# Transformer block with adaptive modulation, causal attention and top-two expert routing

A Trainium2 kernel in Tile, and a series of changes to it. Each change is traced through the code, then its result is given.

The kernel walks over the heads of four batches: it projects queries, keys and values, forms causal softmax weights, turns them through a DRAM buffer, and mixes them with the values on TensorE, whose order is fixed by `manual_schedule`. After a batch's attention, `down` and `route` pick two experts per token, `place` computes row numbers, and `bring` scatters the tokens into zeroed DRAM tables. `all_ffn` then steps through 20 hidden chunks for each batch, with a `PLAN` and a list of running generators feeding loads, gathers and output work between chunks. Tiles come from tagged pools in SBUF and PSUM, so tiles of one tag share a fixed number of slots. Data dependences are tracked by the framework, while `issue_after` and `pool_order` add issue-order edges on one engine.

## The inputs

The reference program's inputs, by name, type and shape:

~~~text
L0_attn_x: float32 [4, 512, 256]
L0_attn_W_K: float32 [16, 128, 256]
L0_attn_W_Q: float32 [16, 128, 256]
L0_attn_W_V: float32 [16, 128, 256]
L0_attn_W_O: float32 [256, 2048]
L0_ffn_down_w: float32 [256, 128]
L0_ffn_down_b: float32 [128]
L0_ffn_up_w: float32 [128, 256]
L0_ffn_up_b: float32 [256]
L0_ffn_router_w: float32 [256, 8]
L0_ffn_router_b: float32 [8]
L0_ffn_shared_w1: float32 [128, 128]
L0_ffn_shared_b1: float32 [128]
L0_ffn_shared_w2: float32 [128, 128]
L0_ffn_shared_b2: float32 [128]
L0_ffn_core_w: float32 [256, 256]
L0_ffn_core_b: float32 [256]
L0_ffn_e0_w1: float32 [128, 128]
L0_ffn_e0_b1: float32 [128]
L0_ffn_e0_w2: float32 [128, 128]
L0_ffn_e0_b2: float32 [128]
L0_ffn_e1_w1: float32 [128, 256]
L0_ffn_e1_b1: float32 [256]
L0_ffn_e1_w2: float32 [256, 128]
L0_ffn_e1_b2: float32 [128]
L0_ffn_e2_w1: float32 [128, 384]
L0_ffn_e2_b1: float32 [384]
L0_ffn_e2_w2: float32 [384, 128]
L0_ffn_e2_b2: float32 [128]
L0_ffn_e3_w1: float32 [128, 512]
L0_ffn_e3_b1: float32 [512]
L0_ffn_e3_w2: float32 [512, 128]
L0_ffn_e3_b2: float32 [128]
L0_ffn_e4_w1: float32 [128, 128]
L0_ffn_e4_b1: float32 [128]
L0_ffn_e4_w2: float32 [128, 128]
L0_ffn_e4_b2: float32 [128]
L0_ffn_e5_w1: float32 [128, 256]
L0_ffn_e5_b1: float32 [256]
L0_ffn_e5_w2: float32 [256, 128]
L0_ffn_e5_b2: float32 [128]
L0_ffn_e6_w1: float32 [128, 384]
L0_ffn_e6_b1: float32 [384]
L0_ffn_e6_w2: float32 [384, 128]
L0_ffn_e6_b2: float32 [128]
L0_ffn_e7_w1: float32 [128, 512]
L0_ffn_e7_b1: float32 [512]
L0_ffn_e7_w2: float32 [512, 128]
L0_ffn_e7_b2: float32 [128]
L0_c: float32 [4, 256]
L0_wmod: float32 [256, 1536]
~~~

## The kernel

This version passes the check below. Parts that the changes do not touch are left out, as marked.

~~~python
from contextlib import ExitStack
from itertools import chain
import numpy as np
import concourse.bass as bass
import concourse.tile as tile
from concourse import mybir
from concourse.bass import ts
from concourse.masks import make_causal_mask, make_identity
from concourse._compat import with_exitstack
F32 = mybir.dt.float32
F32R = mybir.dt.float32r
I32 = mybir.dt.int32
AF = mybir.ActivationFunctionType
ALU = mybir.AluOpType
AX = mybir.AxisListType
PSUM = bass.MemoryType.PSUM
P = 128
B, S, D = 4, 512, 256
H, DH = 16, 128
NT = S // P
DC = D // P
HG = 4
NG = H // HG
L = 128
HID = (128, 256, 384, 512, 128, 256, 384, 512)
E = len(HID)
NCH = sum(HID) // P
COST_LAMBDA = 1e-07
LN_EPS = 1e-05
SCALE = 1.0 / DH**0.5
MASKED = -1e10
BIG = 3e38
ORDER = (3, 2, 0, 6, 4, 5, 1, 7)
PLACE = tuple(sum(HID[:e]) // P + c for e in ORDER for c in range(HID[e] // P))
# ... lines 35 to 43 left out
UNITS = {
# ... lines 45 to 51 left out
DOWN_AT = (2 * NCH + 8) * P
C_B1, C_B2, C_DOWN = 0, NCH + 1, NCH + 1 + E + 1
C_END = C_DOWN + 1
R_ROUTER, R_COST, R_DESC = 2 * D, 2 * D + E, 2 * D + 2 * E
R_END = R_DESC + E
E_AT = (256, 0, 384, 768)
E_STEP = 384
E_END = 1280
R = 32
NB = P // R
PAIR_AT = (0, 4, 7, 9)
PAIRS = 10
X = PAIRS * R
X_LAST = PAIR_AT[NT - 1] * R
LAG = 3
FFN_LAG = 3
PLACES = 256
WARM = 14
FIRST_UNITS = (
# ... lines 71 to 76 left out
LOAD_AT = {
# ... lines 78 to 83 left out
ZERO_AT = 22
# ... lines 85 to 99 left out
):
    nc = tc.nc
    const = ctx.enter_context(tc.tile_pool(name="const", bufs=1))
    work = ctx.enter_context(tc.tile_pool(name="work", bufs=2))
    small = ctx.enter_context(tc.tile_pool(name="small", bufs=2))
    psum = ctx.enter_context(tc.tile_pool(name="psum", bufs=2, space=PSUM))
    dram = ctx.enter_context(tc.tile_pool(name="dram", bufs=1, space=bass.MemoryType.DRAM))
# ... lines 107 to 111 left out
    def f32(a: bass.AP) -> bass.AP:
        return a.bitcast(F32)
    def rest(eng, lo, full, hi):
        return eng.tensor_tensor(lo, full, f32(hi), ALU.subtract)
    ctx.enter_context(tc.manual_schedule(engines={mybir.EngineType.PE}))
    xs = []
    for b in range(B):
        xs.append(const.tile([P, NT, D], F32, tag=f"x{b}", name=f"x{b}"))
# ... lines 120 to 127 left out
    ct = const.tile([P, C_END], F32, tag="cols", name="cols")
    nc.scalar.dma_start(ct, cols)
    b1 = ct[:, C_B1:C_B2]
    cT = const.tile([P, DC, B], F32, tag="cT", name="cT")
# ... lines 132 to 134 left out
    def load_wm(n: int):
        for c in range(DC):
            tag = ("zh", "zl")[c]
            wm[n, c] = work.tile([P, 512], F32, tag=tag, name=f"wmod_{n}_{c}", bufs=3)
            nc.sync.dma_start(wm[n, c], wmod[ts(c, P), ts(n, 512)])
    def load_runs(to: bass.AP, src: list):
        at = 0
        for a in src:
# ... lines 143 to 145 left out
    def stage_unit(src, nm: str):
        st = work.tile([P, 512], F32, tag="stage", name=f"st_{nm}")
        recent_dma[0] = nc.sync.dma_start(st, src).ins
        return st
    def load_unit(src, nm: str, early: bool = False, by=nc.gpsimd):
        return part_unit(stage_unit(src, nm), nm, early, by)
    def part_unit(st, nm: str, early: bool, by=nc.gpsimd):
        u = const.tile([P, 2, 512], F32R, tag="wu", name=nm, bufs=10)
        hi, lo = u[:, 0], u[:, 1]
        if early:
            nc.scalar.copy(hi, st)
        else:
            nc.gpsimd.tensor_scalar(hi, st, 1.0, 1.0, ALU.mult, ALU.mult)
        if by is not None:
            rest(by, lo, st, hi)
        return hi, lo
# ... lines 162 to 168 left out
    def load_wf(u: str):
        wf_u[u] = const.tile([P, 8 * P], F32, tag="wu", name=f"wf_{u}", bufs=10)
# ... lines 171 to 181 left out
    def stage_first():
        if first_units:
            nm, i, n, place = first_units.pop(0)
            units, src = {"wqk": (wqk_u, wqk), "wv": (wv_u, wv), "wo": (wo_u, wo)}[nm]
            first_staged.append((n, place, units, i, f"{nm}{i}", stage_unit(src[i], f"{nm}{i}")))
    def part_first(n: int, place: int):
        while first_staged and first_staged[0][:2] == (n, place):
            _, _, units, i, nm, st = first_staged.pop(0)
# ... lines 190 to 192 left out
    rt = const.tile([P, R_END - R_ROUTER], F32, tag="rows", name="rows")
    nc.sync.dma_start(rt, rows[R_ROUTER:].partition_broadcast(P))
    router_w = const.tile([P, DC, E], F32, tag="router", name="router")
# ... lines 196 to 198 left out
    minus_half = const.tile([P, NT], F32, tag="minus_half", name="minus_half")
    nc.gpsimd.memset(minus_half, -0.5)
    ident = const.tile([P, P], F32, tag="ident", name="ident")
    make_identity(nc, ident)
    mask = const.tile([P, NT, P], F32, tag="mask", name="mask")
# ... lines 204 to 210 left out
    def keep_warm(n: int, tag: str):
        pw = psum.tile([P, P], F32, tag=tag, name=f"pw_{tag}", bufs=1)
# ... lines 213 to 215 left out
    sc_e = small.tile([P, DC, B], F32, bufs=1, tag="silu_e", name="sc_e")
    sc = small.tile([P, DC, B], F32, bufs=1, tag="silu", name="sc")
    def mod_w(c: int, f: int, n: int) -> bass.AP:
        return wm[f // 512, c][:, f % 512 : f % 512 + n]
    modT = const.tile([P, 8, B], F32, tag="modT", name="modT")
# ... lines 221 to 234 left out
    gates_d = dram.tile([B, 2, D], F32, tag="gates", name="gates_d")
    GATES = B * 2 * DC
    def second_modulation():
        pt = psum.tile([P, 8, B], F32, tag="pj", name="pt_mod_1", bufs=3)
# ... lines 239 to 241 left out
        sgn, mag, g = (
            small.tile([P, GATES], F32, bufs=1, tag=f"gate_{k}", name=f"g_{k}") for k in "smg"
# ... lines 244 to 252 left out
    def store_gates():
        pg = psum.tile([GATES, P], F32, tag="pj", name="pg", bufs=3)
        nc.tensor.transpose(pg, gates_at[0], ident)
        rows_g = work.tile([GATES, P], F32, tag="tmp", name="g_rows")
        nc.vector.tensor_copy(rows_g, pg)
        nc.sync.dma_start(gates_d.rearrange("b i (c p) -> (b i c) p", p=P), rows_g)
    def gate_rows(b: int, which: int):
        t = const.tile([P, D], F32, tag=f"gate{b}", name=f"gate_{b}_{which}")
        nc.sync.dma_start(t, gates_d[b, which].partition_broadcast(P))
        return t
    def normed(b: int, which: int):
        st = small.tile([P, NT, 6], F32, tag="st", name=f"st_{b}_{which}")
        mv = small.tile([P, NT, 2], F32, tag="mv", name=f"mv_{b}_{which}")
# ... lines 266 to 271 left out
        rstd = small.tile([P, NT], F32, tag="rstd", name=f"rstd_{b}_{which}")
# ... lines 273 to 276 left out
        xn = xns[b, which] = work.tile([P, DC, NT, P], F32, tag="xn", name=f"xn_{b}_{which}", bufs=1)
# ... lines 278 to 292 left out
    def modulated(b: int, which: int):
        xn = xns[b, which]
        if which:
            h2[b] = const.tile([P, DC, S], F32, tag=f"hTh{b}", name=f"h2_{b}")
        else:
            hi = const.tile([P, DC, S], F32R, tag=f"hTh{b}", name=f"hTh_{b}")
            lo = const.tile([P, DC, S], F32R, tag=f"hTl{b}", name=f"hTl_{b}")
            hT[b] = hi, lo
        whole = []
        def turn(c: int):
            ptr = psum.tile([P, S], F32, tag="pj", name=f"ptn_{b}_{which}_{c}", bufs=3)
            for t in range(NT):
                nc.tensor.transpose(ptr[:, ts(t, P)], xn[:, c, t, :], ident)
            whole.append(ptr)
# ... lines 307 to 325 left out
    vs: dict[tuple[int, int], tuple] = {}
    def all_of(f, *args):
        for _ in f(*args):
            pass
# ... lines 330 to 333 left out
    def values(b: int, pr: int, u: int):
        hh, hl = hT[b]
        if u == 0:
            vs[b, pr] = (
                work.tile([P, NT - 1, 2 * DH], F32R, tag="vh", name=f"vh_{b}_{pr}", bufs=3),
                work.tile([P, NT - 1, 2 * DH], F32R, tag="vl", name=f"vl_{b}_{pr}", bufs=3),
                work.tile([P, 2 * DH], F32, tag="vf", name=f"vf_{b}_{pr}", bufs=3),
            )
        vh, vl, vf = vs[b, pr]
        pv = psum.tile([P, 2, 2 * DH], F32, tag="pj", name=f"pv_{b}_{pr}_{u}", bufs=3)
        for t in range(2):
            tok = ts(2 * u + t, P)
            for c in range(DC):
                mm3(
                    pv[:, t, :],
                    (hh[:, c, tok], hl[:, c, tok]),
                    part(wv_u[pr], c * 2 * DH, 2 * DH),
                    c == 0,
                    c == DC - 1,
                )
        n = 2 if u == 0 else 1
        s = slice(2 * u, 2 * u + n)
        nc.scalar.copy(vh[:, s, :], pv[:, :n, :])
        rest(nc.vector, vl[:, s, :], pv[:, :n, :], vh[:, s, :])
        if u:
            nc.scalar.copy(vf, pv[:, 1, :])
    def project(b: int, h: int, w: int):
        hh, hl = hT[b]
        nm = "qk"[w]
        pp = psum.tile([P, S], F32, tag="pj", name=f"p{nm}_{b}_{h}", bufs=3)
# ... lines 364 to 372 left out
    def projected(b: int, h: int, w: int, pp):
        nm = "qk"[w]
        f = 0 if w else P
        first = work.tile([P, P], F32, tag=f"{nm}f", name=f"{nm}f_{b}_{h}")
        hi = work.tile([P, S - f], F32R, tag=f"{nm}h", name=f"{nm}h_{b}_{h}")
        lo = work.tile([P, S - f], F32R, tag=f"{nm}l", name=f"{nm}l_{b}_{h}")
# ... lines 379 to 382 left out
    def weights(b: int, h: int, q, k):
        e = work.tile([P, E_END], F32, tag="e", name=f"e_{b}_{h}")
        nm = small.tile([P, NT], F32, tag="nmax", name=f"nmax_{b}_{h}", bufs=4)
        tot = small.tile([P, NT], F32, tag="tot", name=f"tot_{b}_{h}", bufs=4)
        inv = small.tile([P, NT], F32, tag="inv", name=f"inv_{b}_{h}", bufs=4)
        for t in range(NT):
            n = (t + 1) * P
            ps = psum.tile([P, S], F32, tag="sc", name=f"ps_{b}_{h}_{t}")
# ... lines 391 to 413 left out
    def turned(b: int, h: int, e):
        tb = work.tile([P, NB, X], F32, tag="T", name=f"T_{b}_{h}")
# ... lines 416 to 426 left out
        moved = dram.tile([NB, R, NB, X], F32, tag="moved", name=f"moved_{b}_{h}")
        for a in range(NB):
            nc.sync.dma_start(
                moved[:, :, a, :].rearrange("i s x -> s i x"), tb[a * R : (a + 1) * R]
            )
        aT = work.tile([P, NB, X], F32, tag="aT", name=f"aT_{b}_{h}", bufs=3)
        nc.sync.dma_start(aT, moved.rearrange("i s a x -> (i s) a x"))
        return aT
    def parted(b: int, h: int, aT):
        hi = work.tile([P, NB, X_LAST], F32R, tag="aTh", name=f"aTh_{b}_{h}")
        full = aT[:, :, :X_LAST]
        nc.scalar.copy(hi, full)
        lo = full.bitcast(F32R)
        if last_heads:
            rest(nc.vector, lo, full, hi)
        else:
            rest(nc.gpsimd, lo, full, hi)
        return hi, lo, aT[:, :, X_LAST:]
    def mixed(b: int, h: int, aT):
        hi, lo, last = aT
        vh, vl, vf = vs[b, h // 2]
        d = ts(h % 2, DH)
        pz = psum.tile([P, NB, NT, R], F32, tag="av", name=f"pz_{b}_{h}", bufs=1)
        for c in range(NT - 1):
            s = slice(PAIR_AT[c] * R, PAIR_AT[c + 1] * R)
            mm3(pz[:, :, c:, :], (vh[:, c, d], vl[:, c, d]), (hi[:, :, s], lo[:, :, s]), c == 0, False)
        nc.tensor.matmul(pz[:, :, NT - 1, :], lhsT=vf[:, d], rhs=last, start=False, stop=True)
        zh = work.tile([P, S], F32R, tag="zh", name=f"zh_{b}_{h}", bufs=3)
        zl = work.tile([P, S], F32R, tag="zl", name=f"zl_{b}_{h}", bufs=3)
        by_block = "p (t a r) -> p a t r"
        recent["z"] = nc.scalar.copy(zh.rearrange(by_block, a=NB, r=R), pz).ins
        recent["zl"] = rest(
            nc.vector,
            zl.rearrange(by_block, a=NB, r=R),
            pz,
            zh.rearrange(by_block, a=NB, r=R),
        ).ins
        return zh, zl
    pool_order: list = []
    in_order: list = []
    last_heads: list = []
    def on_pool(f, *args):
        with ExitStack() as behind:
            for ins in pool_order:
                behind.enter_context(tc.issue_after(ins))
            done_last = f(*args).ins
        if in_order:
            pool_order[:] = [done_last]
    def pair(a: bass.AP) -> bass.AP:
        return a.unsqueeze(1).to_broadcast([P, 2, a.shape[-1]])
    outs: dict[tuple[int, int], list] = {}
    def project_out(b: int, h: int, z):
        g, j = h // HG, h % HG
        if j == 0:
            outs[b, g] = [
                psum.tile([P, 2, D], F32, tag=f"po{u}", name=f"po_{b}_{g}_{u}", bufs=1)
                for u in range(NT // 2)
            ]
        for u, po in enumerate(outs[b, g]):
# ... lines 486 to 494 left out
            if j == HG - 1:
                tmp = work.tile([P, 2, D], F32, tag="tmp", name=f"tmp_{b}_{g}_{u}")
# ... lines 497 to 505 left out
    def per_tile(a: bass.AP, n: int = NT) -> bass.AP:
        return a.unsqueeze(1).to_broadcast([P, n, a.shape[-1]])
    dtok: dict[int, bass.AP] = {}
    logits: dict[int, bass.AP] = {}
    def down(b: int, also: str = ""):
        dtok[b] = work.tile([P, NT, L], F32, tag="spread", name=f"dtok_{b}{also}", bufs=1)
        lg = logits[b] = small.tile([P, NT, E], F32, tag="r_lg", name=f"r_lg_{b}{also}", bufs=2)
        for u in range(NT // 2):
            pd = psum.tile([P, 2, L + E], F32, tag="pj", name=f"pd_{b}_{u}{also}", bufs=3)
            for t in range(2):
                for c in range(DC):
                    nc.tensor.matmul(
                        pd[:, t, :],
                        lhsT=h2[b][:, c, ts(2 * u + t, P)],
                        rhs=dr[:, c, :],
                        start=c == 0 and t == 0,
                        stop=c == DC - 1 and t == 1,
                    )
            two = slice(2 * u, 2 * u + 2)
            nc.vector.tensor_tensor(lg[:, two, :], pd[:, :, L:], per_tile(rbias, 2), ALU.add)
            nc.vector.tensor_tensor(dtok[b][:, two, :], pd[:, :, :L], per_tile(dbias, 2), ALU.add)
            yield
    def route(b: int):
        def t2(nm):
            return small.tile([P, NT], F32, tag=f"r_{nm}", name=f"r_{nm}_{b}", bufs=2)
        def t3(nm):
            return small.tile([P, NT, E], F32, tag=f"r_{nm}", name=f"r_{nm}_{b}", bufs=2)
        lg, s = logits[b], t3("s")
        m, sm, f, g2 = (t2(nm) for nm in ("m", "sm", "f", "g2"))
        hot = hot2[b] = small.tile([P, 2, NT, E], F32, tag="hot", name=f"hot_{b}", bufs=2)
        g = gates2[b] = small.tile([P, 2, NT], F32, tag="g", name=f"g_{b}", bufs=B)
        g1 = g[:, 0]
        def top(to):
            nc.vector.tensor_reduce(m, lg, AX.X, ALU.max)
            nc.vector.tensor_tensor(lg, lg, per_token(m), ALU.subtract)
            yield
            nc.vector.scalar_tensor_tensor(s, lg, 0.0, per_tile(desc), op0=ALU.is_ge, op1=ALU.mult)
            nc.vector.tensor_reduce(f, s, AX.X, ALU.max)
            yield
            nc.vector.tensor_tensor(to, s, per_token(f), ALU.is_equal)
        def from_tanh(to, spare):
            nc.vector.tensor_scalar(spare, to, -1.0, 1.0, ALU.mult, ALU.add)
            nc.vector.reciprocal(spare, spare)
            yield
            nc.vector.scalar_tensor_tensor(to, to, 1.0, spare, op0=ALU.add, op1=ALU.mult)
        yield from top(hot[:, 0])
        ex = t3("ex")
        half = t3("half")
        nc.vector.tensor_scalar(half, lg, 0.5, None, ALU.mult)
        yield
        nc.vector.scalar_tensor_tensor(lg, hot[:, 0], -BIG, lg, op0=ALU.mult, op1=ALU.add)
        yield from top(hot[:, 1])
        mn = mine[b] = small.tile([P, NT, E], F32, tag="mine", name=f"mine_{b}", bufs=2)
        nc.vector.tensor_tensor(mn, hot[:, 0], hot[:, 1], ALU.add)
        yield "mine"
        nc.scalar.activation(ex, half, AF.Tanh)
        nc.scalar.activation(g1, m, AF.Tanh, scale=0.5)
        yield
        yield from from_tanh(ex, s)
        nc.vector.tensor_reduce(sm, ex, AX.X, ALU.add)
        yield
        nc.vector.reciprocal(sm, sm)
        yield from from_tanh(g1, g2)
        yield
        nc.vector.scalar_tensor_tensor(g1, g1, 1.0, sm, op0=ALU.subtract, op1=ALU.mult)
        yield
        yield
        yield
        nc.scalar.activation(g1, g1, AF.Tanh, scale=-0.5)
        yield
        yield
        nc.vector.tensor_scalar(g[:, 1], g1, -0.5, 0.5, ALU.mult, ALU.add)
        nc.vector.tensor_scalar(g1, g1, 0.5, 0.5, ALU.mult, ALU.add)
    tri = const.tile([P, P], F32, tag="tri", name="tri")
    one = const.tile([P, 1], F32, tag="one", name="one")
    ones = one.to_broadcast([P, P])
    over = const.tile([P, B], F32, tag="over", name="over")
    table = [dram.tile([E * S, L], F32, tag=f"table{b}", name=f"table{b}") for b in range(B)]
    given = [dram.tile([E * S, L], F32, tag=f"given{b}", name=f"given{b}") for b in range(B)]
    def order_constants():
# ... lines 586 to 596 left out
        pb = psum.tile([P, L], F32, tag="pj", name="pdb", bufs=3)
# ... lines 598 to 605 left out
    HALF = E * PLACES
    ZERO_ROWS = 6
    def clear(a: bass.AP, at: int, half: int = 0, src=mask):
        n = min(ZERO_ROWS, HALF // P - at)
        rows_t = a[half * HALF : (half + 1) * HALF, :].rearrange("(p r) l -> p r l", p=P)
        nc.sync.dma_start(
            rows_t[:, at : at + n, :].rearrange("p (a r) l -> p a (r l)", a=2),
            src[:, : n // 2, :]
            .rearrange("p r l -> p (r l)")
            .unsqueeze(1)
            .to_broadcast([P, 2, n // 2 * L]),
        )
    dF: dict[int, bass.AP] = {}
    def turn_hidden(b: int, to, also: str = ""):
        pt = psum.tile([P, S], F32, tag="pj", name=f"ptk_{b}{also}", bufs=3)
        for t in range(NT):
            nc.tensor.transpose(pt[:, ts(t, P)], dtok[b][:, t, :], ident)
        dF[b] = to
        nc.scalar.copy(to, pt)
    HIDDEN_TAG = ("vh", "vl")
    def hidden_tile(b: int):
        return work.tile([P, S], F32, tag=HIDDEN_TAG[b % 2], name=f"dF_{b}", bufs=3)
    def place(b: int):
        pp = psum.tile([P, NT, E], F32, tag="pj", name=f"pp_{b}", bufs=3)
        mn = mine[b]
        nc.tensor.matmul(pp, lhsT=tri, rhs=mn, start=True, stop=False)
        for t in range(NT - 1):
            n = NT - 1 - t
            nc.tensor.matmul(
                pp[:, t + 1 :, :],
                lhsT=ones,
                rhs=mn[:, t : t + 1, :].to_broadcast([P, n, E]),
                start=False,
                stop=t == NT - 2,
            )
        pos = small.tile([P, NT, E], F32, tag="r_half", name=f"pos_{b}", bufs=2)
        nc.vector.tensor_scalar(
            pos, pp, float(PLACES), float((E - 1) * PLACES), ALU.is_ge, ALU.mult
        )
        nc.vector.tensor_tensor(pos, pos, pp, ALU.add)
        yield
        nc.vector.tensor_tensor(pos, pos, per_tile(first_place), ALU.add)
        at = hot2[b]
        nc.vector.tensor_tensor(at, at, pos.unsqueeze(1).to_broadcast([P, 2, NT, E]), ALU.mult)
        yield
        at_sum = small.tile([P, 2, NT], F32, tag="at_sum", name=f"at_sum_{b}", bufs=2)
        nc.vector.tensor_reduce(at_sum, at, AX.X, ALU.add)
        places[b] = small.tile([P, 2 * NT], I32, tag="places", name=f"places_{b}", bufs=B)
        nc.vector.tensor_copy(places[b], at_sum.rearrange("p k t -> p (k t)"))
        most = small.tile([P, E], F32, tag="most", name=f"most_{b}", bufs=2)
        nc.vector.tensor_tensor(most, pp[:, NT - 1, :], mn[:, NT - 1, :], ALU.add)
        nc.vector.tensor_reduce(over[:, b : b + 1], most, AX.X, ALU.max)
        yield
    at_rows: set = set()
    def bring(b: int):
        brought: list = []
        for t in range(NT):
            for k in range(2):
                with ExitStack() as behind:
                    for ins in pool_order:
                        behind.enter_context(tc.issue_after(ins))
                    sent = nc.gpsimd.indirect_dma_start(
                        table[b][:, :],
                        bass.IndirectOffsetOnAxis(
                            ap=places[b][:, k * NT + t : k * NT + t + 1], axis=0
                        ),
                        dtok[b][:, t, :],
                        None,
                    ).ins
                for other in brought:
                    tc.declare_no_dep(sent, other, reason="no two tokens have the same row")
                brought.append(sent)
        if in_order:
            pool_order[:] = brought
        at_rows.add(b)
        yield
    def w1(i: int):
        return wf_u["first0" if i < 8 else "first1" if i < 16 else "mixed"][:, ts(i % 8, P)]
    def w2(i: int):
        u, at = ("second0", i) if i < 8 else ("second1", i - 8) if i < 16 else ("mixed", i - 12)
        return wf_u[u][:, ts(at, P)]
    cvec = const.tile([P, 1], F32, tag="cvec", name="cvec")
    CHUNKS = [(e, c, HID[e] // P) for e in ORDER for c in range(HID[e] // P)]
    rest_state: dict[str, bass.AP] = {}
    def constant():
        gb = rest_state["gb"] = small.tile([P, NCH], F32, tag="gb", name="gb", bufs=1)
        nc.scalar.activation(gb, b1[:, :NCH], AF.Gelu)
        total = rest_state["b2"] = small.tile([P, 1], F32, tag="b2s", name="b2s", bufs=1)
        nc.vector.tensor_reduce(total, ct[:, C_B2 : C_B2 + E], AX.X, ALU.add)
        nc.vector.scalar_tensor_tensor(
            total, ct[:, C_B2 + E : C_B2 + E + 1], 0.1, total, op0=ALU.mult, op1=ALU.add
        )
        w = wf_u["core"][:, 7 * P :]
        nc.vector.tensor_scalar(w, w, 0.1, None, ALU.mult)
    def idle_rows(half: int):
        if half == 0:
            rest_state["idle"] = work.tile([P, E, L], F32, tag="e", name="idle")
        pi = psum.tile([P, E // 2, L], F32, tag="pj", name=f"pi_{half}", bufs=3)
# ... lines 704 to 715 left out
    def idle_sum():
        row = work.tile([P, L], F32, tag="tmp", name="idle_row")
        nc.vector.tensor_reduce(
            row, rest_state["idle"].rearrange("p e l -> p l e"), AX.X, ALU.add
        )
        rest_state["row"] = row
    def idle_column():
        row = rest_state["row"]
        pc = psum.tile([P, 1], F32, tag="pj", name="pc", bufs=3)
        nc.tensor.matmul(pc, lhsT=row, rhs=ident[:, :1], start=True, stop=True)
        nc.vector.tensor_tensor(cvec, rest_state["b2"], pc, ALU.add)
    def output_bias():
        out_b = work.tile([P, 2, D], F32, tag="tmp", name="out_b")
        nc.sync.dma_start(
            out_b.rearrange("p k d -> p (k d)"), rows[:R_ROUTER].partition_broadcast(P)
        )
        obias = const.tile([P, D], F32, tag="mask", name="obias")
        nc.vector.tensor_tensor(obias, out_b[:, 0, :], out_b[:, 1, :], ALU.add)
        return obias
    class Experts:
# ... lines 736 to 740 left out
        def rows(self, t: bass.AP, i: int):
            at = self.at * E + 2 * i * PLACES
            return t[at : at + 2 * PLACES, :]
        def get(self, i: int):
            tag = "stage" if self.b == 0 and i < 2 else "kh"
            got = self.got[i] = work.tile([P, 2 * PLACES], F32, tag=tag, name=f"got_{self.nm}_{i}")
            assert self.b in at_rows
            rows_t = self.rows(table[self.b], i)
            for a in range(NB):
                nc.sync.dma_start(
                    got[a * R : (a + 1) * R].rearrange("r (j l) -> r j l", l=R),
                    rows_t[:, a * R : (a + 1) * R].rearrange("(j r) l -> r j l", r=R),
                )
        def turn(self, i: int, by_gelu: bool = True):
            full = self.ready[i] = work.tile(
                [P, 2 * PLACES], F32, tag="kl", name=f"full_{self.nm}_{i}"
            )
            nc.vector.transpose(full, self.got[i])
            if self.b == 0 and by_gelu:
                nc.scalar.activation(full, full, AF.Gelu)
        def second(self, k: int, hid, acc):
# ... lines 762 to 774 left out
            y = work.tile([P, 2, tiles, L], F32, tag="stage", name=f"y_{self.nm}_{i}")
# ... lines 776 to 787 left out
    class Chunks:
# ... lines 789 to 792 left out
        def first(self, m, k: int, narrow: bool = False):
# ... lines 794 to 796 left out
            ph = psum.tile(
# ... lines 798 to 810 left out
            hid = work.tile([P, PLACES], F32, tag=("qh", "ql")[self.at % 2], name=f"hid_{m.nm}_{k}")
# ... lines 812 to 814 left out
        def second(self):
            m, k, hid = self.going.pop(0)
            e, c, n = CHUNKS[k]
            if c == 0 and ORDER.index(e) % 2 == 0:
                tag = "pj" if self.accs == 0 else ACC[self.accs % 2]
                self.acc = psum.tile(
                    [P, S], F32, tag=tag, name=f"acc_{m.nm}_{e}", bufs=3 if tag == "pj" else 1
                )
                self.accs += 1
            m.second(k, hid, self.acc)
    ACC = ("po0", "po1")
    experts = [Experts(b) for b in range(B)]
    shared_act: dict[int, bass.AP] = {}
    def shared(b: int, also: str = ""):
        ph = psum.tile([P, S], F32, tag="pj", name=f"ph_shared_{b}{also}", bufs=3)
        nc.tensor.matmul(ph, lhsT=wf_u["core"][:, 6 * P : 7 * P], rhs=dF[b], start=True, stop=True)
        act = shared_act[b] = work.tile(
# ... lines 832 to 837 left out
    def take(b: int, also: str = ""):
        y = taken[b] = work.tile([P, 2, NT, L], F32, tag="aT", name=f"taken_{b}{also}", bufs=3)
        for t in range(NT):
            for k in range(2):
                on_pool(
                    nc.gpsimd.indirect_dma_start,
                    y[:, k, t, :],
                    None,
                    given[b][:, :],
                    bass.IndirectOffsetOnAxis(ap=places[b][:, k * NT + t : k * NT + t + 1], axis=0),
                )
            yield
    def gated(b: int):
        y, g = taken[b], gates2[b]
        for t in range(NT):
            nc.scalar.activation(y[:, 0, t, :], y[:, 0, t, :], AF.Copy, scale=g[:, 0, t : t + 1])
            nc.vector.scalar_tensor_tensor(
                y[:, 0, t, :],
                y[:, 1, t, :],
                g[:, 1, t : t + 1],
                y[:, 0, t, :],
                op0=ALU.mult,
                op1=ALU.add,
            )
            yield
    sums: dict[int, bass.AP] = {}
    def combine(b: int, tiles=range(NT), also: str = ""):
        n = len(tiles) * P
        at = tiles[0] * P
        po = psum.tile([P, S], F32, tag="pj", name=f"po_sum_{b}_{at}{also}", bufs=3)[:, :n]
        nc.tensor.matmul(
            po,
            lhsT=wf_u["core"][:, 7 * P :],
            rhs=shared_act[b][:, at : at + n],
            start=True,
            stop=False,
        )
        for i, t in enumerate(tiles):
            nc.tensor.matmul(
                po[:, ts(i, P)],
                lhsT=taken[b][:, 0, t, :],
                rhs=ident,
                start=False,
                stop=i == len(tiles) - 1,
            )
        if at == 0:
            sums[b] = work.tile([P, S], F32, tag="T", name=f"sum_{b}{also}")
        nc.scalar.activation(sums[b][:, at : at + n], po, AF.Identity, bias=cvec)
    gx: dict[int, bass.AP] = {}
    def core_inputs(b: int):
        gx[b] = const.tile([P, DC, S], F32, tag=f"hTl{b}", name=f"gx_{b}")
# ... lines 889 to 894 left out
    def gate_bias(b: int):
        gbias = work.tile([P, D], F32, tag="vf", name=f"gbias_{b}", bufs=3)
# ... lines 897 to 903 left out
    def core(b: int, u: int, also: str = ""):
        py = pys[b, u] = psum.tile([P, 2, D], F32, tag="pj", name=f"py_{b}_{u}{also}", bufs=3)
        for t in range(2):
            for c in range(DC):
                nc.tensor.matmul(
                    py[:, t, :],
                    lhsT=gx[b][:, c, ts(2 * u + t, P)],
                    rhs=wf_u["core"][:, c * D : (c + 1) * D],
                    start=c == 0 and t == 0,
                    stop=False,
                )
    def up(b: int, u: int, last: bool = False, also: str = ""):
        py = pys[b, u]
        y = work.tile([P, 2, D], F32, tag="tmp", name=f"y_{b}_{u}{also}")
        xu = xs[b][:, 2 * u : 2 * u + 2, :]
        r0 = b * S + 2 * u * P
        for t in range(2):
            nc.tensor.matmul(
                py[:, t, :],
                lhsT=sums[b][:, ts(2 * u + t, P)],
                rhs=wf_u["core"][:, 4 * P : 6 * P],
                start=False,
                stop=t == 1,
            )
        if not last:
            nc.vector.tensor_tensor(y, py, pair(gate_b[b]), ALU.mult)
            on_pool(nc.gpsimd.tensor_tensor, y, y, xu, ALU.add)
            stores.append((out[r0 : r0 + 2 * P, :].rearrange("(t p) d -> p t d", p=P), y))
            return
        for t in range(2):
            nc.vector.tensor_tensor(y[:, t, :], py[:, t, :], gate_b[b], ALU.mult)
            nc.vector.tensor_tensor(y[:, t, :], y[:, t, :], xu[:, t, :], ALU.add)
            nc.sync.dma_start(out[r0 + t * P : r0 + (t + 1) * P, :], y[:, t, :])
    stores: list = []
    def store():
        for to, y in stores:
            nc.sync.dma_start(to, y)
        stores.clear()
    def second_norm(b: int):
        yield from normed(b, 1)
        yield
        yield from modulated(b, 1)
        yield
        yield
        yield from tokens(b)
    def tokens(b: int):
        yield from down(b)
        yield from to_experts(b)
        yield
        yield
        yield from to_rows(b)
    routing: dict = {}
    def to_experts(b: int):
        routing[b] = route(b)
        for at in routing[b]:
            if at == "mine":
                return
            yield
    def to_rows(b: int):
        nc.scalar.activation(dtok[b], dtok[b], AF.Gelu)
        moves = chain(place(b), bring(b))
        while next(moves, "end") != "end" or next(routing[b], "end") != "end":
            yield
    def turned_late(b: int):
        turn_hidden(b, hidden_tile(b))
    def all_ffn():
        row = Chunks()
        running: list = []
        def begin(g, every: int = 1):
            running.append((g, every, at))
        def later_do(f, *args):
# ... lines 975 to 978 left out
        at = 0
        PLAN: dict[int, list] = {}
        def plan(n: int, f, *args):
            PLAN.setdefault(n, []).append((f, args))
        plan(2, lambda: begin(second_norm(2)))
        plan(0, lambda: begin(to_rows(1)))
        plan(1, idle_rows, 0)
        plan(8, idle_rows, 1)
        plan(10, idle_sum)
        plan(16, idle_column)
        plan(6, lambda: rest_state.update(obias=output_bias()))
        for b, n in ((0, 9), (1, 20), (2, 38), (3, 50)):
            if b == 0:
                plan(n - 3, hidden_gelu, b)
            else:
                plan(n - 6, turned_late, b)
            plan(n, shared, b)
# ... lines 996 to 998 left out
        for b, n in ((0, 14), (1, 14), (2, 47), (3, 62)):
            plan(n - 4, load_gate, b)
            plan(n, lambda b=b: begin(gate_bias(b), 2))
        for b, n in ((0, 29), (1, 49), (2, 69)):
            plan(n, lambda b=b: begin(take(b), 2))
            plan(n + 10, lambda b=b: begin(gated(b)))
            if b < 2:
                plan(n + 12, core, b, 0)
                plan(n + 13, core, b, 1)
                plan(n + 15, combine, b)
                plan(n + 17, up, b, 0)
                plan(n + 18, up, b, 1)
                plan(n + 25, store)
# ... lines 1012 to 1022 left out
        for m in experts:
            for k in range(NCH):
# ... lines 1025 to 1034 left out
                yield
        while row.going:
            row.second()
        for g, *_ in running:
            all_of(lambda g=g: g)
        core(2, 0)
        core(2, 1)
        combine(2)
        last = take(3)
        weighed = gated(3)
        next(last)
        next(last)
        up(2, 0)
        next(last)
        next(last)
        up(2, 1)
        store()
        core(3, 0)
        core(3, 1)
        next(weighed)
        next(weighed)
        combine(3, range(2))
        up(3, 0, True)
        next(weighed)
        next(weighed)
        combine(3, range(2, NT))
        up(3, 1, True)
        yield
    def left_over():
        zeros = work.tile([P, 3, L], F32, tag="tmp", name="zeros")
        nc.vector.memset(zeros, 0.0)
        for b in range(B):
            for at in range(0, HALF // P, ZERO_ROWS):
                clear(table[b], at, 1, zeros)
            all_of(down, b, "_all")
            nc.scalar.activation(dtok[b], dtok[b], AF.Gelu)
            all_of(bring, b)
            turn_hidden(b, work.tile([P, S], F32, tag="vh", name=f"dF_{b}_all", bufs=3), "_all")
            shared(b, "_all")
            row = Chunks()
            row.accs = 1
            m = Experts(b, PLACES)
            for k in range(NCH):
                i, half = divmod(ORDER.index(CHUNKS[k][0]), 2)
                if i not in m.ready:
                    m.get(i)
                    m.turn(i, False)
                row.first(m, k)
                row.second()
            all_of(take, b, "_all")
            all_of(gated, b)
            for u in range(NT // 2):
                core(b, u, "_all")
            combine(b, also="_all")
            for u in range(NT // 2):
                up(b, u, also="_all")
            store()
    def start():
        nc.scalar.activation(sc_e, cT, AF.Exp, scale=-1.0)
        x0 = xs[0]
        st = small.tile([P, NT, 6], F32, tag="st", name="st_0_0")
        mv = small.tile([P, NT, 2], F32, tag="mv", name="mv_0_0")
        rstd = small.tile([P, NT], F32, tag="rstd", name="rstd_0_0")
# ... lines 1098 to 1107 left out
        pt = psum.tile([P, 4, B], F32, tag="po1", name="pt_mod_0", bufs=1)
        by_column(pt, 0, 0)
        wqk_u[0] = part_unit(st_qk, "wqk0", True, None)
        xn = work.tile([P, NT, D], F32, tag="xn", name="xn_0_0", bufs=1)
# ... lines 1112 to 1117 left out
        shift = small.tile([P, 1], F32, tag="shift", name="shift_0_0", bufs=1)
# ... lines 1119 to 1127 left out
        hh, hl = hT[0] = tuple(
            const.tile([P, DC, S], F32R, tag=f"hT{k}0", name=f"hT{k}_0_0") for k in "hl"
        )
        ptr = [psum.tile([P, S], F32, tag="pj", name=f"ptn_0_0_{c}", bufs=3) for c in range(DC)]
# ... lines 1132 to 1135 left out
        for c in range(DC):
            scale, shift = modT[:, 2 + c, 0:1], modT[:, c, 0:1]
            nc.scalar.activation(hh[:, c, :], ptr[c], AF.Identity, bias=shift, scale=scale)
            full = psum.tile([P, S], F32, tag="sc", name=f"full_0_0_{c}")
# ... lines 1140 to 1142 left out
        pps = [
            psum.tile([P, S], F32, tag=tag, name=f"p{nm}_0_0", bufs=bufs)
# ... lines 1145 to 1165 left out
    N = len(order)
# ... lines 1167 to 1177 left out
    def finish(n: int, b: int, h: int, z):
        project_out(b, h, z)
        if h < H - 1:
            return
        if b < 2:
            later.setdefault(n + 1, []).append((norm_batch, b, 1))
            later.setdefault(n + 3, []).append((modulate, b, 1))
            later.setdefault(n + 4, []).append((down_and_route, b))
            if b == 0:
                later.setdefault(n + 5, []).append((place_early, b))
    def down_and_route(b: int):
        all_of(down, b)
        all_of(to_experts, b)
        if b == 0:
            all_of(lambda: routing[b])
    def place_early(b: int):
        all_of(place, b)
        all_of(bring, b)
        turned_late(b)
    def part_one(k: int):
        b, h, aT = waiting[k]
        waiting[k] = b, h, parted(b, h, aT)
    ctx.enter_context(tc.issue_after(recent["norm"]))
    dr = const.tile([P, DC, L + E], F32, tag="dr", name="dr")
    dbias = const.tile([P, L], F32, tag="dbias", name="dbias")
    rbias = const.tile([P, E], F32, tag="rbias", name="rbias")
    first_place = const.tile([P, E], F32, tag="first_place", name="first_place")
    desc = const.tile([P, E], F32, tag="desc", name="desc")
    def router_parts():
        for c in range(DC):
            nc.sync.dma_start(dr[:, c, :L], wf[:, DOWN_AT + c * L : DOWN_AT + (c + 1) * L])
        rt3 = rt.rearrange("p (k e) -> p k e", e=E)
        biases = small.tile([P, 2, E], F32, tag="biases", name="biases", bufs=1)
        for i, e in enumerate(ORDER):
            nc.vector.tensor_copy(dr[:, :, L + i : L + i + 1], router_w[:, :, e : e + 1])
            nc.vector.tensor_copy(biases[:, :, i : i + 1], rt3[:, :2, e : e + 1])
            nc.vector.tensor_copy(desc[:, i : i + 1], rt3[:, 2, e : e + 1])
            nc.gpsimd.memset(first_place[:, i : i + 1], float(i * PLACES))
        nc.vector.tensor_tensor(rbias, biases[:, 0], biases[:, 1], ALU.subtract)
    later[1] = [(second_modulation,)]
    later[3] = [(store_gates,)]
    for b in range(B):
        later[4 + b] = [(gate_attention, b)]
    later[4 + B] = [(router_parts,)]
    later[5 + B] = [(order_constants,)]
    n = ZERO_AT
    for half, tables in ((0, table), (1, given)):
        for a in tables:
            for at in range(0, HALF // P, ZERO_ROWS):
                later.setdefault(n, []).append((clear, a, at, half))
                n += 1
    staged_units: list = []
    def units_of(n: int) -> list:
        if n >= N:
            return []
        b, h = order[n]
        out = []
        if b == B - 1 and h + HG < H:
            out.append(("wqk", h + HG))
            if h % 2 == 0:
                out.append(("wv", (h + HG) // 2))
        if b == 0 and h >= HG and h % 2 == 0:
            out.append(("wo", h // 2))
        return out
# ... lines 1242 to 1254 left out
    for n, (b, h) in enumerate(order):
# ... lines 1256 to 1266 left out
        e, _, exp, by_sum = next(scores)
        if len(waiting) > 1:
            with tc.issue_after(by_sum), tc.issue_after(exp):
                part_one(-2)
        if h % 2 == 0:
            values(b, h // 2, 1)
        elif nb is not None:
            values(nb, nh // 2, 0)
        if n >= N - 2:
            experts[0].get(n - N + 2)
        if n == N - 2:
            last_heads.append(True)
        if done:
            finish(n, *done.pop())
        if len(waiting) == LAG:
            db, dh, aT = waiting.pop(0)
            done.append((db, dh, mixed(db, dh, aT)))
        with ExitStack() as after:
            if n < HG * (B - 1) and h == 2:
                after.enter_context(tc.issue_after(recent["turned"]))
            waiting.append((b, h, turned(b, h, e)))
        with tc.issue_after(by_sum), tc.issue_after(exp):
            for units, i, nm, st in staged_units:
                units[i] = part_unit(st, nm, True)
        staged_units.clear()
        for nm, i in units_of(n + 1):
            units, src = {"wqk": (wqk_u, wqk), "wv": (wv_u, wv), "wo": (wo_u, wo)}[nm]
            staged_units.append((units, i, f"{nm}{i}", stage_unit(src[i], f"{nm}{i}")))
        with tc.issue_after(by_sum), tc.issue_after(exp):
            part_first(n, 1)
        with tc.issue_after(by_sum):
# ... lines 1298 to 1308 left out
    in_order.append(True)
    with tc.issue_after(recent["z"]), tc.issue_after(recent["zl"]):
        experts[0].turn(0)
        constant()
        part_one(-2)
    steps = all_ffn()
    n = N
    going = True
    while going:
        if done:
            finish(n, *done.pop())
        end_norm()
        if waiting:
            db, dh, aT = waiting.pop(0)
            done.append((db, dh, mixed(db, dh, aT)))
        for i in range(3 if n - N <= 2 else 5):
            going = next(steps, True) is None
            if n == N + 1 and i == 0:
                part_one(-1)
        n += 1
    flags = small.tile([P, 1], F32, tag="flags", name="flags", bufs=1)
    flag = small.tile([P, 1], I32, tag="flag", name="flag", bufs=1)
    nc.vector.tensor_reduce(flags, over, AX.X, ALU.max)
    nc.vector.tensor_scalar(flags, flags, float(PLACES), 1.0, ALU.is_gt, ALU.mult)
    nc.vector.tensor_copy(flag, flags)
    missing = nc.values_load(flag[P - 1 :, :1], min_val=0, max_val=1)
    in_order.clear()
    pool_order.clear()
    with tc.If(missing > 0):
        left_over()
def kernel(**inputs):
    import concourse.bacc as _bacc
    from concourse.bass_utils import run_bass_kernel_spmd as _run
    a = {k.removeprefix("L0_"): np.asarray(v) for k, v in inputs.items()}
    def chunked(w):
# ... lines 1344 to 1392 left out
    for name, v in packed.items():
        v = np.ascontiguousarray(v)
        arrays[f"in_{name}"] = v
        args.append(
            nc.dram_tensor(
# ... lines 1398 to 1400 left out
    args.append(nc.dram_tensor("out_0", (B * S, D), F32, kind="ExternalOutput").ap())
# ... lines 1402 to 1406 left out
~~~

## The check

Each version is built for the chip and then run in the instruction-level simulator with its race detector on. The run must end, and the outputs must be finite and agree with the reference within bounds. A version can fail by a data race (a PSUM bank conflict among them), a semaphore race, a deadlock, NaN or inf, wrong values, a read of memory that it has not written, or a refusal by the build. The simulator fills memory that was never written with NaN and refuses most reads of bytes that still belong to an earlier tile. Tile gives a tile its slot at its first write; tiles of one tag take their slots in the order in which the code first writes them, while other ready work may be reordered; a deadlock over slots is found when the kernel is built.

## Change 1, to the kernel above

~~~diff
--- before.py
+++ after.py
@@ -430,7 +430,7 @@
                 moved[:, :, a, :].rearrange("i s x -> s i x"), tb[a * R : (a + 1) * R]
             )
         aT = work.tile([P, NB, X], F32, tag="aT", name=f"aT_{b}_{h}", bufs=3)
-        nc.sync.dma_start(aT, moved.rearrange("i s a x -> (i s) a x"))
+        recent["moved"] = nc.sync.dma_start(aT, moved.rearrange("i s a x -> (i s) a x")).ins
         return aT
     def parted(b: int, h: int, aT):
         hi = work.tile([P, NB, X_LAST], F32R, tag="aTh", name=f"aTh_{b}_{h}")
@@ -508,7 +508,13 @@
     dtok: dict[int, bass.AP] = {}
     logits: dict[int, bass.AP] = {}
     def down(b: int, also: str = ""):
-        dtok[b] = work.tile([P, NT, L], F32, tag="spread", name=f"dtok_{b}{also}", bufs=1)
+        dtok[b] = work.tile(
+            [P, NT, L],
+            F32,
+            tag=("spread", "spread", "vh", "vl")[b],
+            name=f"dtok_{b}{also}",
+            bufs=3 if b > 1 else 1,
+        )
         lg = logits[b] = small.tile([P, NT, E], F32, tag="r_lg", name=f"r_lg_{b}{also}", bufs=2)
         for u in range(NT // 2):
             pd = psum.tile([P, 2, L + E], F32, tag="pj", name=f"pd_{b}_{u}{also}", bufs=3)
@@ -861,10 +867,12 @@
             )
             yield
     sums: dict[int, bass.AP] = {}
-    def combine(b: int, tiles=range(NT), also: str = ""):
+    begun_sums: dict[tuple[int, int], bass.AP] = {}
+    def begin_sum(b: int, tiles=range(NT), also: str = ""):
         n = len(tiles) * P
         at = tiles[0] * P
-        po = psum.tile([P, S], F32, tag="pj", name=f"po_sum_{b}_{at}{also}", bufs=3)[:, :n]
+        tag, bufs = ("sc", 2) if b else ("pj", 3)
+        po = psum.tile([P, S], F32, tag=tag, name=f"po_sum_{b}_{at}{also}", bufs=bufs)[:, :n]
         nc.tensor.matmul(
             po,
             lhsT=wf_u["core"][:, 7 * P :],
@@ -872,6 +880,13 @@
             start=True,
             stop=False,
         )
+        begun_sums[b, at] = po
+    def combine(b: int, tiles=range(NT), also: str = ""):
+        n = len(tiles) * P
+        at = tiles[0] * P
+        if (b, at) not in begun_sums:
+            begin_sum(b, tiles, also)
+        po = begun_sums.pop((b, at))
         for i, t in enumerate(tiles):
             nc.tensor.matmul(
                 po[:, ts(i, P)],
@@ -1002,7 +1017,7 @@
         for b, n in ((0, 29), (1, 49), (2, 69)):
             plan(n, lambda b=b: begin(take(b), 2))
             plan(n + 10, lambda b=b: begin(gated(b)))
-            if b < 2:
+            if b < 1:
                 plan(n + 12, core, b, 0)
                 plan(n + 13, core, b, 1)
                 plan(n + 15, combine, b)
@@ -1037,29 +1052,37 @@
             row.second()
         for g, *_ in running:
             all_of(lambda g=g: g)
-        core(2, 0)
-        core(2, 1)
+        all_of(take, 3)
+        core(1, 0)
+        core(1, 1)
+        combine(1)
         combine(2)
-        last = take(3)
-        weighed = gated(3)
-        next(last)
-        next(last)
-        up(2, 0)
-        next(last)
-        next(last)
-        up(2, 1)
-        store()
+        for b in (1, 2):
+            if b == 2:
+                core(b, 0)
+                core(b, 1)
+            up(b, 0)
+            up(b, 1)
+            store()
+        halves = range(NT // 2), range(NT // 2, NT)
+        for tiles in halves:
+            begin_sum(3, tiles)
         core(3, 0)
         core(3, 1)
-        next(weighed)
-        next(weighed)
-        combine(3, range(2))
+        all_of(gated, 3)
+        for tiles in halves:
+            combine(3, tiles)
         up(3, 0, True)
-        next(weighed)
-        next(weighed)
-        combine(3, range(2, NT))
         up(3, 1, True)
         yield
+    missing: list = []
+    def load_flag():
+        flags = small.tile([P, 1], F32, tag="flags", name="flags", bufs=1)
+        flag = small.tile([P, 1], I32, tag="flag", name="flag", bufs=1)
+        nc.vector.tensor_reduce(flags, over, AX.X, ALU.max)
+        nc.vector.tensor_scalar(flags, flags, float(PLACES), 1.0, ALU.is_gt, ALU.mult)
+        nc.vector.tensor_copy(flag, flags)
+        return nc.values_load(flag[P - 1 :, :1], min_val=0, max_val=1)
     def left_over():
         zeros = work.tile([P, 3, L], F32, tag="tmp", name="zeros")
         nc.vector.memset(zeros, 0.0)
~~~

`dtok` for batches 2 and 3 moves to tags `vh` and `vl`, `begin_sum` is split from `combine` with `sc` accumulators past batch 0, and the tail is reordered to include batch 1. Two things are to be checked: whether `dtok[2]` and `dtok[3]` get slots freed by work that does not wait on them, and whether each `sc`, `aT` and `T` tile of the tail finds a released slot.

`dtok[2]` and `dtok[3]` hold 4 × 128 fp32 per partition, inside `vh` and `vl` slots sized for 3 × 256. Both tags have three slots. The value tiles there are released by `mixed`, which never reads `dtok`. Beside the value tiles, and outside `left_over`, `vh` serves `dF_0`, `dtok_2` and `dF_2`, and `vl` serves `dF_1`, `dtok_3` and `dF_3`: three tiles for three slots, so no release waits on a new tile.

`combine(1)` and `combine(2)` each fill one `sc` bank and empty it into `sums[b]`. Only then does `begin_sum(3, tiles)` open two, for two slots. By the Trainium skill's PSUM page, the clearing first matmul touches only its own bank, so `core(3, 0)` and `core(3, 1)` in `pj` banks leave both partial sums alone.

In `aT`, `taken_1`, `taken_2` and `taken_3` fill three slots; `taken_0` was last read by `combine(0)` at step 44. In `T`, `sum_3` takes the slot `sum_1` leaves after `up(1, 1)`. `store()` follows the pair of `up` calls of batch 1 and of batch 2, releasing both `tmp` tiles; batch 3's `up` calls store their own.

Verdict: it passes the check.

Result: the version passed the check.

## Change 2, on top of change 1

This one passes the check and is taken as given; a later change starts from it.

~~~diff
--- before.py
+++ after.py
@@ -614,13 +614,16 @@
     def clear(a: bass.AP, at: int, half: int = 0, src=mask):
         n = min(ZERO_ROWS, HALF // P - at)
         rows_t = a[half * HALF : (half + 1) * HALF, :].rearrange("(p r) l -> p r l", p=P)
-        nc.sync.dma_start(
-            rows_t[:, at : at + n, :].rearrange("p (a r) l -> p a (r l)", a=2),
-            src[:, : n // 2, :]
-            .rearrange("p r l -> p (r l)")
-            .unsqueeze(1)
-            .to_broadcast([P, 2, n // 2 * L]),
-        )
+        with ExitStack() as behind:
+            if half == 0 or src is mask:
+                behind.enter_context(tc.issue_after(recent["moved"]))
+            nc.sync.dma_start(
+                rows_t[:, at : at + n, :].rearrange("p (a r) l -> p a (r l)", a=2),
+                src[:, : n // 2, :]
+                .rearrange("p r l -> p (r l)")
+                .unsqueeze(1)
+                .to_broadcast([P, 2, n // 2 * L]),
+            )
     dF: dict[int, bass.AP] = {}
     def turn_hidden(b: int, to, also: str = ""):
         pt = psum.tile([P, S], F32, tag="pj", name=f"ptk_{b}{also}", bufs=3)
@@ -666,6 +669,8 @@
     def bring(b: int):
         brought: list = []
         for t in range(NT):
+            if t and not in_order:
+                yield
             for k in range(2):
                 with ExitStack() as behind:
                     for ins in pool_order:
@@ -996,11 +1001,12 @@
         def plan(n: int, f, *args):
             PLAN.setdefault(n, []).append((f, args))
         plan(2, lambda: begin(second_norm(2)))
-        plan(0, lambda: begin(to_rows(1)))
+        plan(2, lambda: begin(to_rows(1)))
         plan(1, idle_rows, 0)
         plan(8, idle_rows, 1)
         plan(10, idle_sum)
         plan(16, idle_column)
+        plan(56, lambda: missing.append(load_flag()))
         plan(6, lambda: rest_state.update(obias=output_bias()))
         for b, n in ((0, 9), (1, 20), (2, 38), (3, 50)):
             if b == 0:
@@ -1208,15 +1214,25 @@
             later.setdefault(n + 4, []).append((down_and_route, b))
             if b == 0:
                 later.setdefault(n + 5, []).append((place_early, b))
+                later.setdefault(n + 6, []).append((send_more, b))
+                later.setdefault(n + 7, []).append((send_more, b))
+                later.setdefault(n + 8, []).append((send_rest, b))
     def down_and_route(b: int):
         all_of(down, b)
-        all_of(to_experts, b)
         if b == 0:
+            all_of(to_experts, b)
             all_of(lambda: routing[b])
     def place_early(b: int):
         all_of(place, b)
-        all_of(bring, b)
-        turned_late(b)
+        sending[b] = bring(b)
+        next(sending[b])
+    sending: dict = {}
+    def send_more(b: int):
+        next(sending[b])
+        if b not in dF:
+            turned_late(b)
+    def send_rest(b: int):
+        all_of(lambda: sending[b])
     def part_one(k: int):
         b, h, aT = waiting[k]
         waiting[k] = b, h, parted(b, h, aT)
@@ -1227,8 +1243,9 @@
     first_place = const.tile([P, E], F32, tag="first_place", name="first_place")
     desc = const.tile([P, E], F32, tag="desc", name="desc")
     def router_parts():
-        for c in range(DC):
-            nc.sync.dma_start(dr[:, c, :L], wf[:, DOWN_AT + c * L : DOWN_AT + (c + 1) * L])
+        with tc.issue_after(recent["moved"]):
+            for c in range(DC):
+                nc.sync.dma_start(dr[:, c, :L], wf[:, DOWN_AT + c * L : DOWN_AT + (c + 1) * L])
         rt3 = rt.rearrange("p (k e) -> p k e", e=E)
         biases = small.tile([P, 2, E], F32, tag="biases", name="biases", bufs=1)
         for i, e in enumerate(ORDER):
@@ -1295,8 +1312,6 @@
             values(b, h // 2, 1)
         elif nb is not None:
             values(nb, nh // 2, 0)
-        if n >= N - 2:
-            experts[0].get(n - N + 2)
         if n == N - 2:
             last_heads.append(True)
         if done:
@@ -1311,6 +1326,9 @@
         with tc.issue_after(by_sum), tc.issue_after(exp):
             for units, i, nm, st in staged_units:
                 units[i] = part_unit(st, nm, True)
+        if n == N - 1:
+            experts[0].get(0)
+            experts[0].get(1)
         staged_units.clear()
         for nm, i in units_of(n + 1):
             units, src = {"wqk": (wqk_u, wqk), "wv": (wv_u, wv), "wo": (wo_u, wo)}[nm]
@@ -1334,6 +1352,7 @@
         experts[0].turn(0)
         constant()
         part_one(-2)
+        all_of(to_experts, 1)
     steps = all_ffn()
     n = N
     going = True
@@ -1349,15 +1368,9 @@
             if n == N + 1 and i == 0:
                 part_one(-1)
         n += 1
-    flags = small.tile([P, 1], F32, tag="flags", name="flags", bufs=1)
-    flag = small.tile([P, 1], I32, tag="flag", name="flag", bufs=1)
-    nc.vector.tensor_reduce(flags, over, AX.X, ALU.max)
-    nc.vector.tensor_scalar(flags, flags, float(PLACES), 1.0, ALU.is_gt, ALU.mult)
-    nc.vector.tensor_copy(flag, flags)
-    missing = nc.values_load(flag[P - 1 :, :1], min_val=0, max_val=1)
     in_order.clear()
     pool_order.clear()
-    with tc.If(missing > 0):
+    with tc.If(missing[0] > 0):
         left_over()
 def kernel(**inputs):
     import concourse.bacc as _bacc
~~~

## Change 3, to the kernel above

~~~diff
--- before.py
+++ after.py
@@ -1212,7 +1212,7 @@
             nc.vector.tensor_copy(dr[:, :, L + i : L + i + 1], router_w[:, :, e : e + 1])
             nc.vector.tensor_copy(biases[:, :, i : i + 1], rt3[:, :2, e : e + 1])
             nc.vector.tensor_copy(desc[:, i : i + 1], rt3[:, 2, e : e + 1])
-            nc.gpsimd.memset(first_place[:, i : i + 1], float(i * PLACES))
+            nc.gpsimd.memset(first_place[:, i : i + 1], float(i * S))
         nc.vector.tensor_tensor(rbias, biases[:, 0], biases[:, 1], ALU.subtract)
     later[1] = [(second_modulation,)]
     later[3] = [(store_gates,)]
@@ -1220,12 +1220,6 @@
         later[4 + b] = [(gate_attention, b)]
     later[4 + B] = [(router_parts,)]
     later[5 + B] = [(order_constants,)]
-    n = ZERO_AT
-    for half, tables in ((0, table), (1, given)):
-        for a in tables:
-            for at in range(0, HALF // P, ZERO_ROWS):
-                later.setdefault(n, []).append((clear, a, at, half))
-                n += 1
     staged_units: list = []
     def units_of(n: int) -> list:
         if n >= N:
@@ -1274,8 +1268,6 @@
             values(nb, nh // 2, 0)
         if n >= N - 2:
             experts[0].get(n - N + 2)
-        if n == N - 2:
-            last_heads.append(True)
         if done:
             finish(n, *done.pop())
         if len(waiting) == LAG:
@@ -1306,11 +1298,9 @@
             }
         )
     )
-    in_order.append(True)
-    with tc.issue_after(recent["z"]), tc.issue_after(recent["zl"]):
-        experts[0].turn(0)
-        constant()
-        part_one(-2)
+    experts[0].turn(0)
+    constant()
+    part_one(-2)
     steps = all_ffn()
     n = N
     going = True
@@ -1332,8 +1322,6 @@
     nc.vector.tensor_scalar(flags, flags, float(PLACES), 1.0, ALU.is_gt, ALU.mult)
     nc.vector.tensor_copy(flag, flags)
     missing = nc.values_load(flag[P - 1 :, :1], min_val=0, max_val=1)
-    in_order.clear()
-    pool_order.clear()
     with tc.If(missing > 0):
         left_over()
 def kernel(**inputs):
~~~

The change spaces `first_place` by `S` instead of `PLACES`, removes the planned clears of `table` and `given`, and drops the `in_order`, `last_heads` and tail ordering steps. Two things are to be checked: whether every row that `Experts.get` reads from `table` has been written, and whether the row numbers that `place` computes stay inside the tables and match the ranges of `Experts.rows`.

The removed loop planned `clear` for every table, which leaves the scatters of `bring(0)` to fill `table[0]` before `experts[0].get(0)`. `place` computes `pos` as `pp`, plus 7 × 256 = 1792 where `pp` is at least 256, plus `first_place`. For the expert in position 0 that gives rows 0 to 255, or rows from 2048 up. Position 1 now starts at row 512. Rows 256 to 511 are therefore sent no token, whatever the routing. `Experts.rows` gives `get(0)` rows 0 to 511, and its first `nc.sync.dma_start` takes 32 columns of all of them. At least 256 of the rows it reads in `table[0]` were never written, and the simulator holds NaN there.

The new spacing is a second fault. Row 512 opens the range of `get(1)`, meant for positions 2 and 3, so position 1's tokens would meet the wrong experts. Position 4's 257th token would get row 2048 + 256 + 1792 = 4096, one past the table's last row. The first of these comes later and the second needs an expert with more than 256 tokens: without such an expert, the NaN is met in the first load of `get(0)`.

Verdict: it produces NaN or inf.

Result: the version produced NaN or inf.

~~~text
NonfiniteError: table0_146 has 11872 nan elements, 72.4609375%
~~~

## Change 4, on top of change 2

~~~diff
--- before.py
+++ after.py
@@ -947,7 +947,10 @@
             )
         if not last:
             nc.vector.tensor_tensor(y, py, pair(gate_b[b]), ALU.mult)
-            on_pool(nc.gpsimd.tensor_tensor, y, y, xu, ALU.add)
+            if also or b == 0:
+                on_pool(nc.gpsimd.tensor_tensor, y, y, xu, ALU.add)
+            else:
+                nc.vector.tensor_tensor(y, y, xu, ALU.add)
             stores.append((out[r0 : r0 + 2 * P, :].rearrange("(t p) d -> p t d", p=P), y))
             return
         for t in range(2):
@@ -969,8 +972,8 @@
     def tokens(b: int):
         yield from down(b)
         yield from to_experts(b)
-        yield
-        yield
+        for _ in range(4):
+            yield
         yield from to_rows(b)
     routing: dict = {}
     def to_experts(b: int):
@@ -1214,25 +1217,15 @@
             later.setdefault(n + 4, []).append((down_and_route, b))
             if b == 0:
                 later.setdefault(n + 5, []).append((place_early, b))
-                later.setdefault(n + 6, []).append((send_more, b))
-                later.setdefault(n + 7, []).append((send_more, b))
-                later.setdefault(n + 8, []).append((send_rest, b))
     def down_and_route(b: int):
         all_of(down, b)
+        all_of(to_experts, b)
         if b == 0:
-            all_of(to_experts, b)
             all_of(lambda: routing[b])
     def place_early(b: int):
         all_of(place, b)
-        sending[b] = bring(b)
-        next(sending[b])
-    sending: dict = {}
-    def send_more(b: int):
-        next(sending[b])
-        if b not in dF:
-            turned_late(b)
-    def send_rest(b: int):
-        all_of(lambda: sending[b])
+        all_of(bring, b)
+        turned_late(b)
     def part_one(k: int):
         b, h, aT = waiting[k]
         waiting[k] = b, h, parted(b, h, aT)
~~~

The change adds two yields to `tokens`, restores the unsplit `bring(0)`, puts `to_experts` back into `down_and_route` for both batches, and moves `up`'s residual addition to VectorE past batch 0. Two things are to be checked: whether `route(1)` runs only on `logits[1]` as `down` left them, and whether `place` has written every column of `over` before `load_flag` reads it.

`route` works in place on `lg = logits[b]`. Its first `top` subtracts the maximum, the `-BIG` line pushes the first choice to about −3e38, and the second `top` subtracts again. In the version it starts from, `down_and_route` ran only `down` for batch 1, and `all_of(to_experts, 1)` after `part_one(-2)` did the routing. That call stays, while `down_and_route` now also runs `all_of(to_experts, b)` for batch 1. So `route(1)` runs twice on one `logits[1]`.

The second run finds the first choice near −3e38. Its `hot[:, 0]` marks each token's second choice and `hot[:, 1]` the third. `routing[1]`, `hot2[1]`, `mine[1]` and `gates2[1]` now belong to this run, and `to_rows(1)`, begun at step 2, scatters by them. All stays finite: `Tanh` of the huge negative half is −1, and `from_tanh` turns it into 0.

`load_flag` at step 56 only decides whether `left_over` runs. `left_over` calls `down` and `bring` but neither `route` nor `place`, so it would reuse `places[1]` and `gates2[1]`. Whatever `over` holds, batch 1's tokens lose their strongest expert.

Verdict: it gives wrong values.

Result: the version gave wrong values.

~~~text
output 0 (4, 512, 256): relative error 3.041e-01 (under 2e-2 is asked for); farthest at (1, 257, 241): -3.824911594390869 for 3.1388068199157715
~~~
